# A change to a kernel

A Trainium2 kernel in raw Bass. Each change is traced through the code before it is run; then its result is given, and at the end why.

## The inputs

From the reference program:

~~~python
kernel_name = 'mk_decoder_postln_d1_seqx_r4_c0ace6'
~~~

The reference program's inputs, by name, type and shape:

~~~text
x: float32 [4, 512, 256]
ctx_512: float32 [4, 1024, 128]
L0_attn_Wq: float32 [256, 1024]
L0_attn_Wk: float32 [256, 1024]
L0_attn_Wv: float32 [256, 1024]
L0_attn_Wo: float32 [1024, 256]
L0_attn_bo: float32 [256]
L0_xattn_Wk: float32 [256, 256]
L0_xattn_bk: float32 [256]
L0_xattn_Wq: float32 [256, 256]
L0_xattn_bq: float32 [256]
L0_xattn_Wv: float32 [256, 256]
L0_xattn_bv: float32 [256]
L0_xattn_Wck: float32 [128, 256]
L0_xattn_bck: float32 [256]
L0_xattn_Wcq: float32 [256, 256]
L0_xattn_bcq: float32 [256]
L0_xattn_Wcv: float32 [128, 256]
L0_xattn_bcv: float32 [256]
L0_xattn_Wp: float32 [256, 256]
L0_xattn_bp: float32 [256]
L0_ffn_w1: float32 [1024, 256]
L0_ffn_conv_w: float32 [1024, 1, 3]
L0_ffn_conv_b: float32 [1024]
L0_ffn_w2: float32 [256, 1024]
~~~

## The kernel

This version passes the check below. Parts that the changes do not touch are left out, as marked.

~~~python
from contextlib import ExitStack
import concourse.bass as bass
from concourse import mybir
ALU = mybir.AluOpType
ACT = mybir.ActivationFunctionType
AX = mybir.AxisListType
F32 = mybir.dt.float32
F32R = mybir.dt.float32r
BF16 = mybir.dt.bfloat16
F16 = mybir.dt.float16
P = 128
B, S, D = 4, 512, 256
CTX, CD = 1024, 128
H = 16
TT = S // P
KT = D // P
BANK = 512
HID = 1024
HC = HID // P
GRP = 4
ROUND = 12582912.0
EPS = 1e-5
NEG = -1.0e30
class Signal:
    def __init__(self, sem, per_batch, ahead=0):
        self.sem, self.per_batch, self.ahead = sem, per_batch, ahead
    def wait(self, eng, b, n):
        eng.wait_ge(self.sem, b * self.per_batch + (self.ahead + n))
class Attention:
    def __init__(self, name, dh, keys, causal, lag, ring, by_vector, sem):
        self.name, self.dh, self.keys, self.causal = name, dh, keys, causal
        self.lag, self.ring = lag, ring
        self.scale = dh ** -0.5
        self.wide = dh == 64
        self.kt = keys // P
        self.rows = 2 * dh if self.wide else 3 * dh
        self.vcols = 3 * dh + 1
        self.ocols = dh + 1 if self.wide else 3 * dh + 1
        if causal:
            self.units = [[(0, 0)], [(1, 0), (3, 384)], [(2, 0)]]
            self.widths = [512, 512, 256]
            self.row_units = [[(3, 0, 0), (2, 1, 0), (0, 1, 384)], [(1, 2, 0)]]
            self.row_at = {0: 0, 1: 1}
            self.max_at = 0
            self.neg_at = 0
            self.out_at = 2
        else:
            self.units = [[(j, 0)] for j in range(self.kt)]
            self.widths = [512] * self.kt
            self.row_units = [[(i, 2 * (i % 2), 0)] for i in range(TT)]
            self.row_at = {0: 0, 2: 1, 4: 2, 6: 3}
            self.max_at = 5
            self.neg_at = 5
            self.out_at = 4
        self.U, self.R = len(self.units), len(self.row_units)
        self.by_vector = by_vector
        self.nv = len(by_vector)
        self.np = self.U - self.nv
        self.loads = 7 if self.wide else 3
        U, R = self.U, self.R
        self.loaded = [Signal(sem(f"{name}_loaded{s}"), 4 * 16 * self.loads) for s in range(GRP)]
        self.max_rows = [Signal(sem(f"{name}_max_rows{s}"), 4 * 32) for s in range(GRP)]
        self.row_ready = Signal(sem(f"{name}_row_ready"), H * R)
        self.row_read = Signal(sem(f"{name}_row_read"), H * R, 2)
        self.maxed = Signal(sem(f"{name}_maxed"), H)
        self.max_turned = Signal(sem(f"{name}_max_turned"), H)
        self.negated = Signal(sem(f"{name}_negated"), H)
        self.scored = Signal(sem(f"{name}_scored"), H * U)
        self.exped = Signal(sem(f"{name}_exped"), H * U, 2)
        self.split_v = Signal(sem(f"{name}_split_v"), H * self.nv)
        self.split_p = Signal(sem(f"{name}_split_p"), H * self.np)
        self.summed = Signal(sem(f"{name}_summed"), H * U, ring)
        self.stored = Signal(sem(f"{name}_stored"), H, 2)
    def blocks(self, u):
        out = []
        for j, c in self.units[u]:
            for qt in range(j if self.causal else 0, TT):
                out.append((j, qt, c + (qt - (j if self.causal else 0)) * P))
        return out
def owners(units, who):
    count, out = {}, []
    for n in range(units):
        w = who(n)
        count[w] = count.get(w, 0) + 1
        out.append((w, count[w]))
    return out
def decoder_layer(nc, a, out):
    ctx = ExitStack()
    with ctx:
        def sb(name, shape, dt, scope=ctx):
            return scope.enter_context(nc.sbuf_tensor(name, shape, dt))
        def sem(name):
            return ctx.enter_context(nc.semaphore(name))
        def sig(name, per_batch, ahead=0):
            return Signal(sem(name), per_batch, ahead)
# ... lines 96 to 105 left out
        rows = sb("bias_rows", [P, 4, D], F32)
# ... lines 107 to 122 left out
        osum = sb("osum", [P, 2, TT, 16], F32)
        p_self = sb("p_self", [P, 4, BANK], F32)
        pl_self = sb("pl_self", [P, 4, BANK], F16)
        ks2 = sb("ks2", [P, GRP, S], F32R)
        arena = ExitStack()
        qh, ql, kh, kl = (sb(n, [P, 8, S], F32R, arena) for n in ("qh", "ql", "kh", "kl"))
        arena.close()
        arena = ExitStack()
        y1t = sb("y1t", [P, 8, S], F32, arena)
        arena.close()
        arena = ExitStack()
# ... lines 134 to 138 left out
        stage = sb("stage", [P, 4, 2, S], F32R, arena)
# ... lines 140 to 143 left out
        arena = ExitStack()
# ... lines 145 to 157 left out
        arena = ExitStack()
# ... lines 159 to 173 left out
        v64 = sb("v64", [P, H, TT, 193], BF16, vroom)
# ... lines 175 to 181 left out
        sroom = ExitStack()
        wq, wk, wv = (sb(n, [P, KT, H * 64], F32, sroom) for n in ("wq", "wk", "wv"))
        sroom.close()
        sroom = ExitStack()
        qs1, ks1, qs2 = (sb(n, [P, GRP, S], F32R, sroom) for n in ("qs1", "ks1", "qs2"))
        sroom.close()
        sroom = ExitStack()
        qsd = sb("qsd", [64, GRP, S], F32R, sroom)
        ksd = sb("ksd", [64, GRP, CTX], F32R, sroom)
        sroom.close()
        s_held = sb("s_held", [P, 6 * 1024], F32)
        del s_held
        vs64 = sb("vs64", [P, GRP, TT, 193], BF16)
        vs64_room = vs64
# ... lines 196 to 199 left out
        vs16 = sb("vs16", [P, GRP, CTX // P, 49], BF16, yroom)
        yroom.close()
        y1 = sb("y1", [P, TT, H * 64], F32)
        ps = ctx.enter_context(nc.psum_tensor("ps", [P, 4, BANK], F32))
        ps_s = ctx.enter_context(nc.psum_tensor("ps_s", [P, 2, BANK], F32))
        ps_o = ctx.enter_context(nc.psum_tensor("ps_o", [P, 2, BANK], F32))
        scratch = {n: nc.dram_tensor(f"{n}_stack", (H, 48, c), F32).ap()
                   for n, c in (("q", S), ("k", S), ("cq", S), ("ck", CTX))}
        wide = Attention("wide", 64, S, True, 2, 4, (0,), sem)
        near = Attention("near", 16, S, True, 2, 4, (0,), sem)
        cross = Attention("cross", 16, CTX, False, 4, 8, (1, 4, 7), sem)
        wide.v_src, near.v_src, cross.v_src = v64, v16, vc16
# ... lines 212 to 225 left out
        st_out = [sig(f"st_out{s}", 48 * (3 if s < 2 else 2), 48) for s in range(4)]
# ... lines 227 to 235 left out
        hq_done, out_done = sig("hq_done", 2), sig("out_done", 1)
        block = ctx.enter_context(nc.Block())
        everyone = (wide, near, cross)
        def stacks(k):
            return (qs1, ks1) if k.wide else (qsd, ksd)
        def vslots(k):
            return vs64 if k.wide else vs16
        def probs(k):
            return (p_cross, pl_cross) if k is cross else (p_self, pl_self)
        def ysum(k):
            return y1 if k.wide else (y2 if k is near else y3)
        def upper(t):
            return t.bitcast(BF16).rearrange("p (n two) -> p n two", two=2)[:, :, 1]
        def groups(eng, b, body):
            with eng.Fori(0, H // GRP - 1) as g:
                body(g, eng.snap(b * (H // GRP) + g), False)
            body(H // GRP - 1, eng.snap(b * (H // GRP) + (H // GRP - 1)), True)
        def v_dst(m, part):
            t = vc16 if m < 4 else v16
            at = 2 * (m if m < 4 else m - 4)
            return t[:, :, at:at + 2, 16 * part:16 * part + 16].rearrange("p h t d -> p t h d")
        def v_view(m):
            return vrest[:, m % 2, :].rearrange("p (t h d) -> p t h d", t=2, d=16)
        @block.sync
        def _(eng):
# ... lines 261 to 269 left out
            assert len(setup) == SETUP_LOADS
            for dst, src in setup:
                eng.dma_start(dst, src, allow_slow_non_contiguous=True).then_inc(i_loads, 16)
            def load_group(k, i, g_at, v_at):
                s = i % GRP
                dst = k.loaded[s].sem
                if k.wide:
                    half = slice(64 * (i % 2), 64 * (i % 2) + 64)
                    c = g_at * 2 + i // 2
                    at = bass.ds(c, 1)
                    for to, frm in ((qs1[0:64, s, :], qh), (qs1[64:128, s, :], ql), (qs2[0:64, s, :], qh),
                                    (ks1[0:64, s, :], kh), (ks1[64:128, s, :], kh), (ks2[0:64, s, :], kl)):
                        eng.dma_start(to.bitcast(F32).unsqueeze(1), frm[half, at, :].bitcast(F32)).then_inc(dst, 16)
                else:
                    at = bass.ds(g_at * GRP + i, 1)
                    qn, kn = ("q", "k") if k is near else ("cq", "ck")
                    eng.dma_start(qsd[0:48, s, :].bitcast(F32),
                                  scratch[qn][at].rearrange("a r n -> (a r) n")).then_inc(dst, 16)
                    eng.dma_start(ksd[0:48, s, 0:k.keys].bitcast(F32),
                                  scratch[kn][at].rearrange("a r n -> (a r) n")).then_inc(dst, 16)
                at = bass.ds(g_at * GRP + i, 1)
                eng.dma_start(vslots(k)[:, s, 0:k.kt, :].unsqueeze(1), k.v_src[:, at, :, :]).then_inc(dst, 16)
            def max_row(k, i):
                s = i % GRP
                q, r = (qs2, 64) if k.wide else (qsd, 48)
                for part in range(2):
                    eng.dma_start(q[r + part:r + part + 1, s, :].bitcast(F32).rearrange("o (a n) -> o a n", a=TT),
                                  nm[:, s, part, :].bitcast(F32)).then_inc(k.max_rows[s].sem, 16)
            def attend(k, b):
                for i in range(GRP):
                    load_group(k, i, 0, 0)
                k.negated.wait(eng, b, 1)
                max_row(k, 0)
                def body(g, n, last):
                    neg = [eng.snap(n * GRP + (i + 2)) for i in range(GRP)]
                    done = [eng.snap(n * (GRP * k.U) + (k.ring + (i + 1) * k.U)) for i in range(GRP)]
                    for i in range(GRP):
                        if not last or i < GRP - 1:
                            eng.wait_ge(k.negated.sem, neg[i])
                            max_row(k, i + 1)
                        if not last:
                            eng.wait_ge(k.summed.sem, done[i])
                            eng.nop()
                            load_group(k, i + GRP, g, g)
                groups(eng, b, body)
            with eng.Fori(0, B) as b:
                eng.wait_ge(cross.summed.sem, eng.snap(b * cross.summed.per_batch + cross.ring))
# ... lines 317 to 328 left out
                eng.nop()
                eng.wait_ge(p1_dve.sem, lo)
                eng.nop()
                attend(wide, b)
                sm = eng.snap(b * wide.summed.per_batch + (wide.ring + H * wide.U))
                eng.wait_ge(wide.summed.sem, sm)
                for n, name in (("wxck", "L0_xattn_Wck"), ("wxcv", "L0_xattn_Wcv")):
                    eng.dma_start(wx[n][:], a[name]).then_inc(wx_in.sem, 16)
# ... lines 337 to 340 left out
                for n, (which, c, half) in enumerate(STAGED):
                    s = n % 4
                    eng.wait_ge(st_lo.sem, los[n])
                    parts = (0, 1, 0) if which in ("q", "cq") else (0, 0, 1)
                    for r, part in enumerate(parts):
                        eng.dma_start(scratch[which][8 * c:8 * c + 8, 16 * r:16 * r + 16, half * S:half * S + S],
                                      stage[:, s, part, :].bitcast(F32)).then_inc(st_out[s].sem, 16)
                outs = [eng.snap(b * st_out[s].per_batch + st_out[s].ahead + st_out[s].per_batch) for s in range(4)]
                ucs = eng.snap(b * u_c.per_batch + (u_c.ahead + 6))
                for s in range(4):
                    eng.wait_ge(st_out[s].sem, outs[s])
                    eng.nop()
                eng.wait_ge(u_c.sem, ucs)
                eng.nop()
                attend(near, b)
                sm = eng.snap(b * near.summed.per_batch + (near.ring + H * near.U))
                eng.wait_ge(near.summed.sem, sm)
                eng.nop()
                attend(cross, b)
            eng.wait_ge(y_out.sem, y_out.ahead + B * 16)
        @block.tensor
        def _(eng):
            eng.wait_ge(i_sums, 2)
            eng.wait_ge(i_consts, CONSTS)
            eng.matmul(ps[:, 0, 0:2], ones[:, :], wsum[:, :], start=True, stop=True).then_inc(i_total, 1)
            for n in range(8):
                if n == 0:
# ... lines 368 to 381 left out
            def free(b, own, n, act, dve):
                if n >= 4:
                    who, count = own[n - 4]
                    (act if who == "act" else dve).wait(eng, b, count)
            def turn(bank, src, n=4):
                for j in range(n):
                    mm = eng.transpose(bank[:, j * P:(j + 1) * P], src(j), ident[:, :])
                return mm
            def attend(k, b):
                q, kk = stacks(k)
                vs = vslots(k)
                pr, pl = probs(k)
                U, R = k.U, k.R
                def row_unit(n, i, r):
                    if r == 0:
                        eng.wait_ge(k.loaded[i % GRP].sem, (n + (i // GRP + 1)) * (16 * k.loads))
                    eng.wait_ge(k.row_read.sem, n * (GRP * R) + (i * R + r - 1 + k.row_read.ahead))
                    s = i % GRP
                    for qt, bank, c in k.row_units[r]:
                        spans = [(0, P * (qt + 1))] if k.causal else [(0, BANK), (BANK, BANK)]
                        for x, (k0, w) in enumerate(spans):
                            mm = eng.matmul(ps[:, bank + x, c:c + w], q[0:k.rows, s, qt * P:(qt + 1) * P],
                                            kk[0:k.rows, s, k0:k0 + w], start=True, stop=True)
                        if k.causal:
                            mm = eng.matmul(ps[:, bank, c + qt * P:c + (qt + 1) * P], identb[:, :], mask_q[:, :],
                                            start=False, stop=True, skip_group_check=True)
                    mm.then_inc(k.row_ready.sem, 1)
                def turn_max(n, i):
                    eng.wait_ge(k.maxed.sem, n * GRP + (i + 1))
                    if k.causal:
                        dst = ps[0:TT, 3, 0:P]
                    else:
                        eng.wait_ge(k.stored.sem, n * GRP + (i - 1 + k.stored.ahead))
                        dst = ps_o[0:TT, i % 2, 384:384 + P]
                    eng.transpose(dst, mx[:, i % GRP, :], ident[:, :]).then_inc(k.max_turned.sem, 1)
                def score(n, i, u):
                    if u == 0:
                        eng.wait_ge(k.max_rows[i].sem, (n + 1) * 32)
                    eng.wait_ge(k.exped.sem, n * (GRP * U) + (i * U + u - 1 + k.exped.ahead))
                    bank = (i * U + u) % 2
                    for j, c in k.units[u]:
                        q0 = j * P if k.causal else 0
                        w = S - q0
                        dst = ps_s[:, bank, c:c + w]
                        if k.wide:
                            eng.matmul(dst, ks1[:, i, j * P:(j + 1) * P], qs1[:, i, q0:S], start=True, stop=False)
                            mm = eng.matmul(dst, ks2[0:66, i, j * P:(j + 1) * P], qs2[0:66, i, q0:S],
                                            start=False, stop=True)
                        else:
                            mm = eng.matmul(dst, ksd[0:50, i, j * P:(j + 1) * P], qsd[0:50, i, q0:S],
                                            start=True, stop=True)
                        if k.causal:
                            mm = eng.matmul(ps_s[:, bank, c:c + P], identb[:, :], mask_k[:, :],
                                            start=False, stop=True, skip_group_check=True)
                    mm.then_inc(k.scored.sem, 1)
                def weigh(n, i, u):
# ... lines 438 to 440 left out
                    else:
                        at = [x for x in range(U) if x not in k.by_vector].index(u)
                        eng.wait_ge(k.split_p.sem, n * (GRP * k.np) + (i * k.np + at + 1))
                    if u == 0:
                        eng.wait_ge(k.stored.sem, n * GRP + (i - 1 + k.stored.ahead))
# ... lines 446 to 469 left out
                turn_max(n0, 0)
                def body(g, n, last):
                    for t in range(GRP * U + k.lag):
                        i, u = divmod(t, U)
                        if t < GRP * U:
                            score(n, i, u)
                            if u == k.max_at and k.causal and (not last or i < GRP - 1):
                                turn_max(n, i + 1)
                            if u in k.row_at and (not last or i < 2):
                                row_unit(n, i + 2, k.row_at[u])
                        if t >= k.lag:
                            weigh(n, (t - k.lag) // U, (t - k.lag) % U)
                        if t < GRP * U and u == k.max_at and not k.causal and (not last or i < GRP - 1):
                            turn_max(n, i + 1)
# ... lines 484 to 486 left out
            with eng.Fori(0, B) as b:
# ... lines 488 to 511 left out
                for n in range(N2):
                    free(b, own2, n, p2_act, p2_dve)
                    bank = ps[:, n % 4, :]
                    if n < 8:
                        if n == 0:
                            wide.stored.wait(eng, b, H)
                        mm = turn(bank, lambda t, n=n: y1[:, t, n * P:(n + 1) * P])
                    elif n < 10:
# ... lines 520 to 566 left out
                attend(near, b)
                near.stored.wait(eng, b, H)
                attend(cross, b)
                for n in range(N3):
# ... lines 571 to 615 left out
        def _(eng):
# ... lines 617 to 619 left out
            for n in range(8):
# ... lines 621 to 624 left out
                else:
                    dst = w2t[:, 2 * (n - 4):2 * (n - 4) + 2, :].rearrange("p c n -> p (c n)")
                eng.activation(dst, src, ACT.Copy).then_inc(i_kept, 1)
            def attend(k, b):
                pr, _ = probs(k)
                def body(g, n, last):
                    for i in range(GRP):
                        for u in range(k.U):
                            t = i * k.U + u
                            w = k.widths[u]
                            eng.wait_ge(k.scored.sem, n * (GRP * k.U) + (t + 1))
                            eng.wait_ge(k.summed.sem, n * (GRP * k.U) + (t + 1))
                            eng.activation(pr[:, t % k.ring, 0:w], ps_s[:, t % 2, 0:w], ACT.Exp, scale=k.scale)\
                               .then_inc(k.exped.sem, 1)
                groups(eng, b, body)
            def norm_sd(b, n):
                ln_var.wait(eng, b, n)
                eng.activation(sd[:, :], mv[:, :, 1], ACT.Sqrt, bias=eps[:, 0:1]).then_inc(ln_sd.sem, 1)
            with eng.Fori(0, B) as b:
                for n in range(2):
                    p1.wait(eng, b, n + 1)
                    eng.activation(xt[:, n, :], ps[:, n, :], ACT.Copy).then_inc(p1_act.sem, 1)
                def v_mid(v):
                    p1_dve.wait(eng, b, v + 1)
                    t, half = divmod(v, 2)
                    eng.activation(v64[:, 8 * half:8 * half + 8, t, 65:129],
                                   r1[:, v % 2, :].rearrange("p (h d) -> p h d", d=64), ACT.Copy).then_inc(v_b.sem, 1)
                for v in range(8):
                    p1.wait(eng, b, 3 + v)
# ... lines 654 to 660 left out
                for n in range(16):
                    p1.wait(eng, b, 11 + n)
                    c, which = divmod(n, 2)
                    eng.activation((kh if which else qh)[:, c, :], ps[:, (n + 10) % 4, :], ACT.Copy)\
                       .then_inc(qk_hi.sem, 1)
                attend(wide, b)
                for n in (0, 2, 4, 6):
                    p2.wait(eng, b, n + 1)
                    eng.activation(y1t[:, n, :], ps[:, n % 4, :], ACT.Copy).then_inc(p2_act.sem, 1)
                for n in (10, 11):
                    p2.wait(eng, b, n + 1)
                    eng.activation(ct[:, (n - 10) * S:(n - 9) * S], ps[:, n % 4, :], ACT.Copy).then_inc(p2_act.sem, 1)
                def stage_hi(m, n):
                    which, c, half = STAGED[m]
                    p2.wait(eng, b, n + 1)
                    st_out[m % 4].wait(eng, b, 48 * (m // 4))
                    eng.activation(stage[:, m % 4, 0, :], ps[:, n % 4, :], ACT.Identity,
                                   bias=cols[:, COLS[which], c:c + 1]).then_inc(st_hi.sem, 1)
                def v_parts(m):
                    if m < 6:
                        u_f.wait(eng, b, m + 1)
                        eng.activation(v_dst(m, 0), v_view(m), ACT.Copy).then_inc(u_a.sem, 1)
                    if m:
                        u_r.wait(eng, b, m)
                        eng.activation(v_dst(m - 1, 1), v_view(m - 1), ACT.Copy).then_inc(u_b.sem, 1)
                norm_sd(b, 1)
                for m in range(4):
# ... lines 688 to 690 left out
                for n in (20, 21):
                    p2.wait(eng, b, n + 1)
                    eng.activation(xt[:, n - 20, :], ps[:, n % 4, :], ACT.Copy).then_inc(p2_act.sem, 1)
                for m in range(4):
                    stage_hi(4 + m, 22 + m)
# ... lines 696 to 701 left out
                for n in (0, 1):
                    p3.wait(eng, b, n + 1)
                    eng.activation(xt[:, n, :], ps[:, n % 4, :], ACT.Copy).then_inc(p3_act.sem, 1)
                norm_sd(b, 2)
                for n in (4, 5):
# ... lines 707 to 709 left out
                p3.wait(eng, b, 7)
                eng.activation(tokscale[:, :], ps[:, 2, :], ACT.Copy).then_inc(p3_act.sem, 1)
                def silu(c):
                    conved.wait(eng, b, c + 1)
                    eng.activation(ht[:, c, :], conv[:, c % 2, :], ACT.Silu).then_inc(silued.sem, 1)
                    silued.wait(eng, b, c + 1)
                    maxed.wait(eng, b, c - 1)
                    eng.activation(habs[:, c % 2, :], ht[:, c, :], ACT.Abs).then_inc(absed.sem, 1)
# ... lines 718 to 724 left out
                p3.wait(eng, b, 17)
                eng.activation(tokscale[:, :], ps[:, 0, :], ACT.Copy).then_inc(p3_act.sem, 1)
                norm_sd(b, 3)
                out_done.wait(eng, b, 1)
# ... lines 729 to 731 left out
        def _(eng):
            for k in everyone:
                eng.sem_inc(k.row_read.sem, k.row_read.ahead)
                eng.sem_inc(k.stored.sem, k.stored.ahead)
            eng.sem_inc(maxed.sem, maxed.ahead)
            eng.memset(eps[:, :], EPS)
            eng.memset(ks2[64:96, :, :].bitcast(F32), 1.0)
            eng.drain()
            eng.wait_ge(i_loads, 16 * SETUP_LOADS)
            for n, w in enumerate((w1n, w2n)):
                eng.tensor_reduce(wsum[:, n:n + 1], w[:].rearrange("p c n -> p (c n)"), AX.X, ALU.add,
                                  apply_absolute_value=True).then_inc(i_sums, 1)
            eng.wait_ge(i_total, 1)
            eng.tensor_scalar(wscale[:, :], ps[:, 0, 0:2], 1.0 / (HID * D), 1e-5, ALU.mult, ALU.max)
# ... lines 746 to 748 left out
            for n, (w, q) in enumerate(((w1n, w1q), (w2n, w2q))):
# ... lines 750 to 752 left out
                eng.drain()
                eng.tensor_scalar(q[:], w[:], ROUND, None, ALU.subtract).then_inc(i_wq, 1)
            def attend(k, b):
                pr, pl = probs(k)
                U, R = k.U, k.R
                y = ysum(k)
                def row_max(n, i, r):
                    eng.wait_ge(k.row_ready.sem, n * (GRP * R) + (i * R + r + 1))
                    for qt, bank, c in k.row_units[r]:
                        w = P * (qt + 1) if k.causal else CTX
                        src = ps[:, bank:bank + 2, :].rearrange("p a n -> p (a n)") if not k.causal else ps[:, bank, :]
                        op = eng.tensor_reduce(mx[:, i % GRP, qt:qt + 1], src[:, c:c + w], AX.X, ALU.max)
                    op.then_inc(k.row_read.sem, 1)
                    if r == R - 1:
                        eng.drain().then_inc(k.maxed.sem, 1)
                def negate(n, i):
                    eng.wait_ge(k.max_turned.sem, n * GRP + (i + 1))
                    src = ps[0:TT, 3, 0:P] if k.causal else ps_o[0:TT, i % 2, 384:384 + P]
                    s = i % GRP
                    eng.tensor_scalar(nm[:, s, 0, :], src, -1.0, None, ALU.mult)
                    eng.drain()
                    eng.scalar_tensor_tensor(out=nm[:, s, 1, :], in0=src, scalar=-1.0,
                                             in1=nm[:, s, 0, :].bitcast(F32), op0=ALU.mult, op1=ALU.subtract)\
                       .then_inc(k.negated.sem, 1)
                def split(n, i, u):
                    t = i * U + u
                    w = k.widths[u]
                    eng.wait_ge(k.exped.sem, n * (GRP * U) + (t + 1 + k.exped.ahead))
                    s = t % k.ring
                    eng.tensor_tensor(pl[:, s, 0:w], pr[:, s, 0:w], upper(pr[:, s, 0:w]), ALU.subtract)\
                       .then_inc(k.split_v.sem, 1)
                def store(g, n, i):
# ... lines 785 to 789 left out
                                          AX.X, ALU.add)
                    eng.drain()
                    src = o[:, :, 0:64] if k.wide else osum[:, i % 2, :, :]
                    h = g * GRP + i
                    eng.tensor_tensor(y[:, :, bass.ds(h * k.dh, k.dh)], src,
                                      rec[:, i % 2, :].unsqueeze(2).broadcast_to([P, TT, k.dh]), ALU.mult)\
                       .then_inc(k.stored.sem, 1)
# ... lines 797 to 800 left out
                negate(n0, 0)
                def body(g, n, last):
                    for i in range(GRP):
                        for u in range(U):
                            if u == k.neg_at and k.causal and (not last or i < GRP - 1):
                                negate(n, i + 1)
                            if u in k.row_at and (not last or i < 2):
                                row_max(n, i + 2, k.row_at[u])
                            if u in k.by_vector:
                                split(n, i, u)
                            if u == k.out_at and i:
                                store(g, n, i - 1)
                            if u == k.neg_at and not k.causal and (not last or i < GRP - 1):
                                negate(n, i + 1)
                    store(g, n, GRP - 1)
# ... lines 816 to 830 left out
            def scales(src, n, out_scale):
                eng.tensor_scalar(mc[:, :], src, 1e-5, None, ALU.max)
                eng.drain()
                eng.reciprocal(inv[:, :], mc[:, :])
                eng.tensor_scalar(out_scale[:, :], mc[:, :], wscale[:, n:n + 1], 1.0 / 127.0, ALU.mult, ALU.mult)
                eng.drain()
                eng.tensor_scalar(inv[:, :], inv[:, :], 127.0, None, ALU.mult)
                eng.drain()
            with eng.Fori(0, B) as b:
                for v in range(8):
# ... lines 841 to 843 left out
                    eng.tensor_tensor(r1[:, v % 2, :].rearrange("p (h d) -> p h d", d=64),
                                      ps[:, (v + 2) % 4, :].rearrange("p (h d) -> p h d", d=64),
                                      v64[:, 8 * half:8 * half + 8, t, 0:64], ALU.subtract).then_inc(p1_dve.sem, 1)
                for n in range(16):
                    qk_hi.wait(eng, b, n + 1)
                    c, which = divmod(n, 2)
                    hi, lo = (kh, kl) if which else (qh, ql)
                    eng.tensor_tensor(lo[:, c, :], ps[:, (n + 10) % 4, :], hi[:, c, :].bitcast(F32), ALU.subtract)\
                       .then_inc(p1_dve.sem, 1)
                attend(wide, b)
                eng.memset(ksd[32:64, :, :].bitcast(F32), 1.0)
                for n in (1, 3, 5, 7):
                    p2.wait(eng, b, n + 1)
                    eng.tensor_copy(y1t[:, n, :], ps[:, n % 4, :]).then_inc(p2_dve.sem, 1)
                x_bo.wait(eng, b, 1)
                for n in (8, 9):
                    p2.wait(eng, b, n + 1)
                    eng.tensor_tensor(x1[:, 2 * (n - 8):2 * (n - 8) + 2, :],
# ... lines 862 to 865 left out
                def stage_lo(m, n):
                    which, c, half = STAGED[m]
                    st_hi.wait(eng, b, m + 1)
                    eng.scalar_tensor_tensor(out=stage[:, m % 4, 1, :], in0=ps[:, n % 4, :],
                                             scalar=cols[:, COLS[which], c:c + 1],
                                             in1=stage[:, m % 4, 0, :].bitcast(F32), op0=ALU.add,
                                             op1=ALU.subtract).then_inc(p2_dve.sem, 1)
                    eng.drain().then_inc(st_lo.sem, 1)
                def v_rest(m, n):
                    p2.wait(eng, b, n + 1)
                    u_c.wait(eng, b, m - 1)
                    eng.tensor_tensor(vrest[:, m % 2, :].rearrange("p (t d) -> p t d", t=2),
                                      ps[:, n % 4, :].rearrange("p (t d) -> p t d", t=2),
                                      rows[:, 3 if m < 4 else 2, :].unsqueeze(1).broadcast_to([P, 2, D]), ALU.add)\
                       .then_inc(p2_dve.sem, 1)
                    eng.drain().then_inc(u_f.sem, 1)
                    u_a.wait(eng, b, m + 1)
                    eng.tensor_tensor(v_view(m), v_view(m), v_dst(m, 0), ALU.subtract).then_inc(u_r.sem, 1)
                for m in range(4):
                    stage_lo(m, 12 + m)
# ... lines 886 to 916 left out
                eng.drain()
                eng.tensor_scalar(xq[:], tq[:], ROUND, None, ALU.subtract).then_inc(xq_done.sem, 1)
                for t in range(TT):
                    op = eng.tensor_scalar(diag[:, t, :], ident[:, :], d1[:, t:t + 1], None, ALU.mult)
                op.then_inc(diag_done.sem, 1)
                def convolve(c):
                    mid.wait(eng, b, c + 1)
                    for tap, at in ((0, 0), (2, 2)):
                        op = eng.scalar_tensor_tensor(out=conv[:, c % 2, :], in0=hpad[:, c % 3, at:at + S],
                                                      scalar=convw[:, c, tap:tap + 1], in1=conv[:, c % 2, :],
                                                      op0=ALU.mult, op1=ALU.add)
                        if tap == 0:
                            eng.drain()
                    op.then_inc(conved.sem, 1)
                def largest(c):
                    absed.wait(eng, b, c + 1)
                    if c == 0:
                        eng.tensor_copy(hmax[:, :], habs[:, 0, :])
                    else:
                        eng.tensor_tensor(hmax[:, :], hmax[:, :], habs[:, c % 2, :], ALU.max)
                    eng.drain().then_inc(maxed.sem, 1)
# ... lines 938 to 978 left out
        def _(eng):
# ... lines 980 to 995 left out
            def attend(k, b):
                pr, pl = probs(k)
                def body(g, n, last):
                    for i in range(GRP):
                        for u in range(k.U):
                            if u in k.by_vector:
                                continue
                            t = i * k.U + u
                            w = k.widths[u]
                            s = t % k.ring
                            eng.wait_ge(k.exped.sem, n * (GRP * k.U) + (t + 1 + k.exped.ahead))
                            eng.tensor_tensor(pl[:, s, 0:w], pr[:, s, 0:w], upper(pr[:, s, 0:w]), ALU.subtract)\
                               .then_inc(k.split_p.sem, 1)
                groups(eng, b, body)
# ... lines 1010 to 1013 left out
            with eng.Fori(0, B) as b:
                for v in range(8):
                    v_b.wait(eng, b, v + 1)
                    t, half = divmod(v, 2)
                    eng.tensor_tensor(v64[:, 8 * half:8 * half + 8, t, 129:193],
                                      r1[:, v % 2, :].rearrange("p (h d) -> p h d", d=64),
                                      v64[:, 8 * half:8 * half + 8, t, 65:129], ALU.subtract).then_inc(v_c.sem, 1)
                    if v == 0:
                        eng.memset(v64[:, :, :, 64:65], 1.0)
# ... lines 1023 to 1035 left out
SETUP_LOADS = 13
CONSTS = 1
STAGED = [("ck", 0, 0), ("ck", 0, 1), ("ck", 1, 0), ("ck", 1, 1), ("q", 0, 0), ("k", 0, 0), ("q", 1, 0),
          ("k", 1, 0), ("cq", 0, 0), ("cq", 1, 0)]
COLS = {"q": 0, "k": 1, "cq": 2, "ck": 3}
_INS = ['x', 'ctx_512', 'L0_attn_Wq', 'L0_attn_Wk', 'L0_attn_Wv', 'L0_attn_Wo', 'L0_attn_bo', 'L0_xattn_Wk',
# ... lines 1042 to 1044 left out
def kernel(**inputs):
# ... lines 1046 to 1050 left out
    for name in _INS:
        x = np.ascontiguousarray(inputs[name])
        arrays[f"in_{name}"] = x
        aps[name] = nc.dram_tensor(f"in_{name}", x.shape, mybir.dt.from_np(x.dtype), kind="ExternalInput").ap()
    out = nc.dram_tensor("out_y", (B, S, D), F32, kind="ExternalOutput").ap()
# ... lines 1056 to 1059 left out
~~~

## The check

Each version is built for the chip and then run in the instruction-level simulator with its race detector on. The run must end, and the outputs must be finite and agree with the reference within bounds. A version can fail by a data race, a semaphore race, a deadlock, NaN or inf, wrong values, a read of memory that it has not written, or a refusal by the build. The simulator fills memory that was never written with NaN and refuses most reads of bytes that still belong to an earlier tile.

## Change 1, to the kernel above

~~~diff
--- before.py
+++ after.py
@@ -17,10 +17,12 @@
 BANK = 512
 HID = 1024
 HC = HID // P
+KL, QH, QL, KH = range(4)
 GRP = 4
 ROUND = 12582912.0
 EPS = 1e-5
 NEG = -1.0e30
+MAX_ROW = 96
 class Signal:
     def __init__(self, sem, per_batch, ahead=0):
         self.sem, self.per_batch, self.ahead = sem, per_batch, ahead
@@ -33,7 +35,7 @@
         self.scale = dh ** -0.5
         self.wide = dh == 64
         self.kt = keys // P
-        self.rows = 2 * dh if self.wide else 3 * dh
+        self.rows = 2 * dh if self.wide else MAX_ROW
         self.vcols = 3 * dh + 1
         self.ocols = dh + 1 if self.wide else 3 * dh + 1
         if causal:
@@ -56,7 +58,7 @@
         self.by_vector = by_vector
         self.nv = len(by_vector)
         self.np = self.U - self.nv
-        self.loads = 7 if self.wide else 3
+        self.loads = 4 if self.wide else 2
         U, R = self.U, self.R
         self.loaded = [Signal(sem(f"{name}_loaded{s}"), 4 * 16 * self.loads) for s in range(GRP)]
         self.max_rows = [Signal(sem(f"{name}_max_rows{s}"), 4 * 32) for s in range(GRP)]
@@ -123,9 +125,8 @@
         osum = sb("osum", [P, 2, TT, 16], F32)
         p_self = sb("p_self", [P, 4, BANK], F32)
         pl_self = sb("pl_self", [P, 4, BANK], F16)
-        ks2 = sb("ks2", [P, GRP, S], F32R)
         arena = ExitStack()
-        qh, ql, kh, kl = (sb(n, [P, 8, S], F32R, arena) for n in ("qh", "ql", "kh", "kl"))
+        qk = sb("qk", [P, 8, 4, S], F32R, arena)
         arena.close()
         arena = ExitStack()
         y1t = sb("y1t", [P, 8, S], F32, arena)
@@ -183,13 +184,12 @@
         wq, wk, wv = (sb(n, [P, KT, H * 64], F32, sroom) for n in ("wq", "wk", "wv"))
         sroom.close()
         sroom = ExitStack()
-        qs1, ks1, qs2 = (sb(n, [P, GRP, S], F32R, sroom) for n in ("qs1", "ks1", "qs2"))
+        qk1, qk2 = (sb(n, [P, GRP, 2, S], F32R, sroom) for n in ("qk1", "qk2"))
         sroom.close()
         sroom = ExitStack()
-        qsd = sb("qsd", [64, GRP, S], F32R, sroom)
-        ksd = sb("ksd", [64, GRP, CTX], F32R, sroom)
+        qkd = sb("qkd", [P, GRP, S + CTX], F32R, sroom)
         sroom.close()
-        s_held = sb("s_held", [P, 6 * 1024], F32)
+        s_held = sb("s_held", [P, 8 * 1024], F32)
         del s_held
         vs64 = sb("vs64", [P, GRP, TT, 193], BF16)
         vs64_room = vs64
@@ -203,8 +203,8 @@
         ps = ctx.enter_context(nc.psum_tensor("ps", [P, 4, BANK], F32))
         ps_s = ctx.enter_context(nc.psum_tensor("ps_s", [P, 2, BANK], F32))
         ps_o = ctx.enter_context(nc.psum_tensor("ps_o", [P, 2, BANK], F32))
-        scratch = {n: nc.dram_tensor(f"{n}_stack", (H, 48, c), F32).ap()
-                   for n, c in (("q", S), ("k", S), ("cq", S), ("ck", CTX))}
+        near_stack = nc.dram_tensor("near_stack", (H, 48, 2 * S), F32).ap()
+        cross_stack = nc.dram_tensor("cross_stack", (H, 48, S + CTX), F32).ap()
         wide = Attention("wide", 64, S, True, 2, 4, (0,), sem)
         near = Attention("near", 16, S, True, 2, 4, (0,), sem)
         cross = Attention("cross", 16, CTX, False, 4, 8, (1, 4, 7), sem)
@@ -236,8 +236,10 @@
         hq_done, out_done = sig("hq_done", 2), sig("out_done", 1)
         block = ctx.enter_context(nc.Block())
         everyone = (wide, near, cross)
-        def stacks(k):
-            return (qs1, ks1) if k.wide else (qsd, ksd)
+        def q_rows(k, s, rows, lo, hi):
+            return qk1[rows, s, 0, lo:hi] if k.wide else qkd[rows, s, lo:hi]
+        def k_rows(k, s, rows, lo, hi):
+            return qk1[rows, s, 1, lo:hi] if k.wide else qkd[rows, s, S + lo:S + hi]
         def vslots(k):
             return vs64 if k.wide else vs16
         def probs(k):
@@ -270,34 +272,29 @@
             assert len(setup) == SETUP_LOADS
             for dst, src in setup:
                 eng.dma_start(dst, src, allow_slow_non_contiguous=True).then_inc(i_loads, 16)
-            def load_group(k, i, g_at, v_at):
-                s = i % GRP
-                dst = k.loaded[s].sem
+            def load_head(k, s, g):
+                done = k.loaded[s].sem
                 if k.wide:
-                    half = slice(64 * (i % 2), 64 * (i % 2) + 64)
-                    c = g_at * 2 + i // 2
-                    at = bass.ds(c, 1)
-                    for to, frm in ((qs1[0:64, s, :], qh), (qs1[64:128, s, :], ql), (qs2[0:64, s, :], qh),
-                                    (ks1[0:64, s, :], kh), (ks1[64:128, s, :], kh), (ks2[0:64, s, :], kl)):
-                        eng.dma_start(to.bitcast(F32).unsqueeze(1), frm[half, at, :].bitcast(F32)).then_inc(dst, 16)
+                    half, c = slice(64 * (s // 2), 64 * (s // 2) + 64), bass.ds(2 * g + s % 2, 1)
+                    at = bass.ds(g * GRP + (2 * (s % 2) + s // 2), 1)
+                    for to, frm in ((qk1[0:64, s], qk[half, c, QH::2, :]), (qk1[64:128, s], qk[half, c, QL:, :]),
+                                    (qk2[0:64, s], qk[half, c, KL:QL, :])):
+                        eng.dma_start(to.bitcast(F32).unsqueeze(1), frm.bitcast(F32)).then_inc(done, 16)
                 else:
-                    at = bass.ds(g_at * GRP + i, 1)
-                    qn, kn = ("q", "k") if k is near else ("cq", "ck")
-                    eng.dma_start(qsd[0:48, s, :].bitcast(F32),
-                                  scratch[qn][at].rearrange("a r n -> (a r) n")).then_inc(dst, 16)
-                    eng.dma_start(ksd[0:48, s, 0:k.keys].bitcast(F32),
-                                  scratch[kn][at].rearrange("a r n -> (a r) n")).then_inc(dst, 16)
-                at = bass.ds(g_at * GRP + i, 1)
-                eng.dma_start(vslots(k)[:, s, 0:k.kt, :].unsqueeze(1), k.v_src[:, at, :, :]).then_inc(dst, 16)
-            def max_row(k, i):
-                s = i % GRP
-                q, r = (qs2, 64) if k.wide else (qsd, 48)
+                    at = bass.ds(g * GRP + s, 1)
+                    stack = near_stack if k is near else cross_stack
+                    eng.dma_start(qkd[0:48, s, 0:S + k.keys].bitcast(F32),
+                                  stack[at].rearrange("a r n -> (a r) n")).then_inc(done, 16)
+                eng.dma_start(vslots(k)[:, s, 0:k.kt, :].unsqueeze(1), k.v_src[:, at, :, :]).then_inc(done, 16)
+            def max_row(k, s):
                 for part in range(2):
-                    eng.dma_start(q[r + part:r + part + 1, s, :].bitcast(F32).rearrange("o (a n) -> o a n", a=TT),
+                    r = slice(MAX_ROW + part, MAX_ROW + part + 1)
+                    to = qk2[r, s, 1, :] if k.wide else qkd[r, s, 0:S]
+                    eng.dma_start(to.bitcast(F32).rearrange("o (a n) -> o a n", a=TT),
                                   nm[:, s, part, :].bitcast(F32)).then_inc(k.max_rows[s].sem, 16)
             def attend(k, b):
-                for i in range(GRP):
-                    load_group(k, i, 0, 0)
+                for s in range(GRP):
+                    load_head(k, s, 0)
                 k.negated.wait(eng, b, 1)
                 max_row(k, 0)
                 def body(g, n, last):
@@ -306,11 +303,11 @@
                     for i in range(GRP):
                         if not last or i < GRP - 1:
                             eng.wait_ge(k.negated.sem, neg[i])
-                            max_row(k, i + 1)
+                            max_row(k, (i + 1) % GRP)
                         if not last:
                             eng.wait_ge(k.summed.sem, done[i])
                             eng.nop()
-                            load_group(k, i + GRP, g, g)
+                            load_head(k, i, g + 1)
                 groups(eng, b, body)
             with eng.Fori(0, B) as b:
                 eng.wait_ge(cross.summed.sem, eng.snap(b * cross.summed.per_batch + cross.ring))
@@ -341,10 +338,12 @@
                 for n, (which, c, half) in enumerate(STAGED):
                     s = n % 4
                     eng.wait_ge(st_lo.sem, los[n])
-                    parts = (0, 1, 0) if which in ("q", "cq") else (0, 0, 1)
-                    for r, part in enumerate(parts):
-                        eng.dma_start(scratch[which][8 * c:8 * c + 8, 16 * r:16 * r + 16, half * S:half * S + S],
-                                      stage[:, s, part, :].bitcast(F32)).then_inc(st_out[s].sem, 16)
+                    stack = near_stack if which in ("q", "k") else cross_stack
+                    first = half * S + (S if which in ("k", "ck") else 0)
+                    lo_at = 2 if which in ("q", "cq") else 1
+                    for r in range(3):
+                        eng.dma_start(stack[8 * c:8 * c + 8, 16 * r:16 * r + 16, first:first + S],
+                                      stage[:, s, int(r == lo_at), :].bitcast(F32)).then_inc(st_out[s].sem, 16)
                 outs = [eng.snap(b * st_out[s].per_batch + st_out[s].ahead + st_out[s].per_batch) for s in range(4)]
                 ucs = eng.snap(b * u_c.per_batch + (u_c.ahead + 6))
                 for s in range(4):
@@ -388,7 +387,6 @@
                     mm = eng.transpose(bank[:, j * P:(j + 1) * P], src(j), ident[:, :])
                 return mm
             def attend(k, b):
-                q, kk = stacks(k)
                 vs = vslots(k)
                 pr, pl = probs(k)
                 U, R = k.U, k.R
@@ -400,8 +398,8 @@
                     for qt, bank, c in k.row_units[r]:
                         spans = [(0, P * (qt + 1))] if k.causal else [(0, BANK), (BANK, BANK)]
                         for x, (k0, w) in enumerate(spans):
-                            mm = eng.matmul(ps[:, bank + x, c:c + w], q[0:k.rows, s, qt * P:(qt + 1) * P],
-                                            kk[0:k.rows, s, k0:k0 + w], start=True, stop=True)
+                            mm = eng.matmul(ps[:, bank + x, c:c + w], q_rows(k, s, slice(0, k.rows), qt * P, (qt + 1) * P),
+                                            k_rows(k, s, slice(0, k.rows), k0, k0 + w), start=True, stop=True)
                         if k.causal:
                             mm = eng.matmul(ps[:, bank, c + qt * P:c + (qt + 1) * P], identb[:, :], mask_q[:, :],
                                             start=False, stop=True, skip_group_check=True)
@@ -419,16 +417,18 @@
                         eng.wait_ge(k.max_rows[i].sem, (n + 1) * 32)
                     eng.wait_ge(k.exped.sem, n * (GRP * U) + (i * U + u - 1 + k.exped.ahead))
                     bank = (i * U + u) % 2
+                    rows = slice(0, MAX_ROW + 2)
                     for j, c in k.units[u]:
                         q0 = j * P if k.causal else 0
                         w = S - q0
                         dst = ps_s[:, bank, c:c + w]
                         if k.wide:
-                            eng.matmul(dst, ks1[:, i, j * P:(j + 1) * P], qs1[:, i, q0:S], start=True, stop=False)
-                            mm = eng.matmul(dst, ks2[0:66, i, j * P:(j + 1) * P], qs2[0:66, i, q0:S],
+                            eng.matmul(dst, qk1[:, i, 1, j * P:(j + 1) * P], qk1[:, i, 0, q0:S],
+                                       start=True, stop=False)
+                            mm = eng.matmul(dst, qk2[rows, i, 0, j * P:(j + 1) * P], qk2[rows, i, 1, q0:S],
                                             start=False, stop=True)
                         else:
-                            mm = eng.matmul(dst, ksd[0:50, i, j * P:(j + 1) * P], qsd[0:50, i, q0:S],
+                            mm = eng.matmul(dst, k_rows(k, i, rows, j * P, (j + 1) * P), q_rows(k, i, rows, q0, S),
                                             start=True, stop=True)
                         if k.causal:
                             mm = eng.matmul(ps_s[:, bank, c:c + P], identb[:, :], mask_k[:, :],
@@ -661,7 +661,7 @@
                 for n in range(16):
                     p1.wait(eng, b, 11 + n)
                     c, which = divmod(n, 2)
-                    eng.activation((kh if which else qh)[:, c, :], ps[:, (n + 10) % 4, :], ACT.Copy)\
+                    eng.activation(qk[:, c, KH if which else QH, :], ps[:, (n + 10) % 4, :], ACT.Copy)\
                        .then_inc(qk_hi.sem, 1)
                 attend(wide, b)
                 for n in (0, 2, 4, 6):
@@ -735,7 +735,6 @@
                 eng.sem_inc(k.stored.sem, k.stored.ahead)
             eng.sem_inc(maxed.sem, maxed.ahead)
             eng.memset(eps[:, :], EPS)
-            eng.memset(ks2[64:96, :, :].bitcast(F32), 1.0)
             eng.drain()
             eng.wait_ge(i_loads, 16 * SETUP_LOADS)
             for n, w in enumerate((w1n, w2n)):
@@ -790,7 +789,7 @@
                                           AX.X, ALU.add)
                     eng.drain()
                     src = o[:, :, 0:64] if k.wide else osum[:, i % 2, :, :]
-                    h = g * GRP + i
+                    h = g * GRP + (2 * (i % 2) + i // 2 if k.wide else i)
                     eng.tensor_tensor(y[:, :, bass.ds(h * k.dh, k.dh)], src,
                                       rec[:, i % 2, :].unsqueeze(2).broadcast_to([P, TT, k.dh]), ALU.mult)\
                        .then_inc(k.stored.sem, 1)
@@ -847,14 +846,18 @@
                 for n in range(16):
                     qk_hi.wait(eng, b, n + 1)
                     c, which = divmod(n, 2)
-                    hi, lo = (kh, kl) if which else (qh, ql)
-                    eng.tensor_tensor(lo[:, c, :], ps[:, (n + 10) % 4, :], hi[:, c, :].bitcast(F32), ALU.subtract)\
+                    if n == 14:
+                        eng.memset(qk2[64:96].bitcast(F32), 0.0)
+                        eng.memset(qk2[96:128, :, 0, :].bitcast(F32), 1.0)
+                    eng.tensor_tensor(qk[:, c, KL if which else QL, :], ps[:, (n + 10) % 4, :],
+                                      qk[:, c, KH if which else QH, :].bitcast(F32), ALU.subtract)\
                        .then_inc(p1_dve.sem, 1)
                 attend(wide, b)
-                eng.memset(ksd[32:64, :, :].bitcast(F32), 1.0)
                 for n in (1, 3, 5, 7):
                     p2.wait(eng, b, n + 1)
                     eng.tensor_copy(y1t[:, n, :], ps[:, n % 4, :]).then_inc(p2_dve.sem, 1)
+                eng.memset(qkd[0:96].bitcast(F32), 0.0)
+                eng.memset(qkd[96:128, :, S:S + CTX].bitcast(F32), 1.0)
                 x_bo.wait(eng, b, 1)
                 for n in (8, 9):
                     p2.wait(eng, b, n + 1)
~~~

### Trace

1. Hunks in order.
- Constants `KL, QH, QL, KH = range(4)` and `MAX_ROW = 96`; `rows` for near and cross goes 48 → 96.
- `loads` goes 7 → 4 and 3 → 2.
- `ks2` goes. `qh/ql/kh/kl` become `qk` [P, 8, 4, S].
- `qs1, ks1, qs2` become `qk1, qk2`; `qsd, ksd` become `qkd` [P, 4, 1536]; `s_held` grows.
- Four DRAM stacks become `near_stack` and `cross_stack`.
- `stacks` becomes `q_rows`/`k_rows`.
- Sync: `load_head`, `max_row`, and the staged stores.
- Tensor: operands of `row_unit` and `score`.
- Scalar: destination of the hi copy.
- Vector: `ks2` memset removed; head index in `store`; memsets of `qk2` at n == 14; `qkd` memsets moved and widened.

2. Space. `qk` is 8·4·512·4 = 65536 bytes, the same as four buffers of 16384. `qk1` and `qk2` are 4·2·512·4 = 16384 each, 32768 together. `qkd` is 4·1536·4 = 24576, and `wq, wk, wv` are 3·8192 = 24576. `s_held` is 8·1024·4 = 32768, so it covers the largest member. The removed `ks2` gave back 8192 and `s_held` took 8192, so the printed total is unchanged.

3. Wide operand contents. `QH::2` on an extent of 4 selects 1 and 3, that is QH and KH, so `qk1[0:64, s]` holds q = qh, k = kh. `QL:` selects 2 and 3, so rows 64:128 hold q = ql, k = kh. `KL:QL` selects 0 and 1, so `qk2[0:64]` holds slot 0 = kl, slot 1 = qh. Score uses `qk1[:, i, 1, ...]` against `qk1[:, i, 0, ...]`, giving kh·qh + kh·ql, and `qk2` slot 0 against slot 1, giving kl·qh. The old program had the same three products. Each DMA is [64,1,2,512] on both sides after `unsqueeze(1)`. Partitions come from dim 0 only, as the Trainium skill (DMA: Bandwidth & Descriptors) demands for an SBUF side.

4. Do the slots carry the head that V and the output expect? Slot s reads half s // 2 of chunk 2g + s % 2, which is head 4g + 2(s % 2) + s // 2. Slots 0..3 at g = 0: chunk 0 low = head 0; chunk 1 low = 2; chunk 0 high = 1; chunk 1 high = 3. V uses `at = g * GRP + (2 * (s % 2) + s // 2)`: 0, 2, 1, 3. `store` uses `g * GRP + (2 * (i % 2) + i // 2 if k.wide else i)`: 0, 2, 1, 3. At g = 3 the heads are 12, 14, 13, 15. Near and cross keep s and i. All three agree.

5. Loop indices on sync. Before the loop `load_head(k, s, 0)` fills four slots. In body g, i, `load_head(k, i, g + 1)`: g = 0 loads group 1, g = 2 loads group 3, and the last body loads none. Old `g*2 + (i+4)//2` equalled chunk 2(g+1) + i//2, the same group. `max_row(k, (i + 1) % GRP)` gives 1, 2, 3, 0, as the old internal `s = i % GRP` did.

6. Semaphore counts. Wide issues three q/k loads and one V load per head: 4·16 = 64, and the tensor wait is a multiple of `16 * k.loads` = 64. Near and cross issue 1 + 1: 32. Four groups per batch give 256 and 128, matching `4 * 16 * self.loads`. Each wait asks for the full sum of the slot's loads, and the next load of that slot is held back by `summed`, so no later increment can fill an earlier wait. Max rows still make 32 per head, and staged stores still make 3·16 = 48.

7. Is every byte of `qk2[0:98]` written before `score`? Rows 0:64 come by DMA, both slots. Rows 64:96 come from `memset(qk2[64:96], 0.0)`, both slots. Rows 96:98 of slot 0 come from the ones memset over 96:128. Rows 96:98 of slot 1 come from `max_row`, awaited by `max_rows[i]`. The contribution is 1·(row 96) + 1·(row 97), as with the old rows 64 and 65. The zero rows meet zeros, so no NaN enters.

8. Does the `qk2` memset run over weights that are still read? `qk2` sits at bytes 16384..32768 of the room, over `wv` (16384..24576). Projection order is p1 units 1-2, then V units 3-10, then Q/K from 11. At n = 14 vector has passed `qk_hi.wait(eng, b, 15)`, and scalar had passed p1 count 25. MATMULs complete in program order per the Trainium skill (TensorE: Matmul & The Clock Gate), so every V matmul is finished. Q/K units 14 and 15 still read `wq` and `wk`, at bytes 0..16384, which the memset does not touch.

9. Is that memset ordered before the DMAs and matmuls? It precedes the n = 14 and n = 15 subtractions, which increment `p1_dve`. Sync runs `eng.wait_ge(p1_dve.sem, lo)` before `attend(wide, b)`; the definition of `lo` is left out. The first loads overwrite the `wk` bytes that unit n = 15 reads, in the old layout too, so `lo` likely includes n = 15. The VectorE queue is strict FIFO, and the later increments follow the memset. The DMAs write rows 0:64 and 96:98 slot 1, neither of which the memset touches. Tensor reaches the memset rows only after `loaded`, which follows that wait.

10. `qkd` and its memsets. Row units read rows 0:96: 0:48 loaded, 48:96 zero. Score reads 0:98: q rows 96 and 97 from `max_row`, k rows 96:98 ones over S:1536, enough for both 512 and 1024 keys. The zero memset of rows 0:96 must land before the first near load. Sync first waits for `st_lo`, which `eng.drain().then_inc(st_lo.sem, 1)` raises later in vector's program, so the memset is complete. Against the past, vector has finished the wide stores, and the p2 waits come after `attend(wide)` on tensor, so no `qk1`/`qk2` read is outstanding. The move past four `y1t` copies adds no wait cycle: those copies wait for p2 counts up to 8, and p2 needs nothing from this memset.

11. Partition legality of the memsets: starts at 64 (32 rows), 96 (32 rows) and 0 (96 rows), all SBUF and F32 views of F32R. The matmul operands both start at partition 0 with 96, 98 or 128 rows, within the array.

12. Staged stores. For q, `lo_at = 2` gives hi, hi, lo; for k, `lo_at = 1` gives hi, lo, hi. Row products are qh·kh, qh·kl, ql·kh, the old set in another order. `first`: q 0; k 512; cq 0; ck half 0 at 512 and half 1 at 1024, ending at 1536. Columns match `S + lo`. Reloading [48, 1024] or [48, 1536] matches `0:S + k.keys`. Stores of q and k into one tensor cover disjoint columns, and the three r stores cover disjoint rows.

13. Slot reuse by merged DMA. Near group 1 of slot 0 overwrites q and k together after `summed` reaches 4 + 3 = 7 at n = 0, when head 0's last weigh is done, so its scores are done. Cross uses 8 + 8 = 16. `attend(cross)` starts after the full near sum, so its first `qkd` loads are safe. `max_row` touches rows 96:98 while row units read only 0:96.

14. Arena overlap. The element order inside `qk` changed from plane-major to chunk-major. `y1t` now lies over chunks 0 and 1, and is written after wide attention, whose last loads finished before its scores. The remaining arena members are partly left out, so lifetimes across batches cannot be compared byte by byte. Vector reads `qk[:, c, KH or QH]` after `qk_hi`, the same bytes that scalar wrote.

15. Names. Printed uses of `qs1, ks1, qs2, ks2, qsd, ksd, qh, kl, scratch, stacks` are all replaced. Local `rows` in `score` shadows the bias buffer only there, where the bias is not used. Parts of `attend` and `store` are left out.

16. Weighing. Layout, head permutation, counts and initialised rows all close. The riskiest new access is the `qk2` memset over `wv` at n == 14, closed by `qk_hi.wait(eng, b, n + 1)` with in-order matmuls. The residual risk is an unseen arena neighbour, or an indexing form such as `QH::2` beside `bass.ds`. The forecast is that the version passes.

Verdict before the run: it passes the check (chance of passing: 87 in 100).

### Result

The version passed the check.

## Why change 1 passed

A near version deadlocked:

~~~text
DeadlockException: Deadlock detected!
simulate(): machine quiescent with 9 timeline(s) still parked — deadlock:
  Core 0: PE waits for SP, SP waits for PE.
  The program has branches, so an instruction said to be still to come may never run.
  Core 0: PE is stuck at I-947 (RegisterAlu, just before kernel.py:405): wide_loaded0 (Sem100) is 64 and must be >= 128. SP I-102 (DMACopy, kernel.py:283) adds 16 on each pass of its loop, and SP is stuck in that loop at I-6436; 7 more instructions would add to it.
[cut]
~~~

From that version to this one (the hunks that bear on the fault; 2 others are left out):

~~~diff
--- before.py
+++ after.py
@@ -273,22 +273,18 @@
             for dst, src in setup:
                 eng.dma_start(dst, src, allow_slow_non_contiguous=True).then_inc(i_loads, 16)
-            def load_pair(k, pair, g):
-                done = k.loaded[pair].sem
-                slots = slice(2 * pair, 2 * pair + 2)
+            def load_head(k, s, g):
+                done = k.loaded[s].sem
                 if k.wide:
-                    half = slice(64 * pair, 64 * pair + 64)
-                    for to, frm in ((qk1[0:64, slots], qk[half, bass.ds(2 * g, 2), QH::2, :]),
-                                    (qk1[64:128, slots], qk[half, bass.ds(2 * g, 2), QL:, :]),
-                                    (qk2[0:64, slots], qk[half, bass.ds(2 * g, 2), KL:QL, :])):
-                        eng.dma_start(to.bitcast(F32), frm.bitcast(F32)).then_inc(done, 16)
-                    heads = v64[:].rearrange("p (a two) t d -> p two a (t d)", two=2)[:, pair, bass.ds(2 * g, 2), :]
-                    eng.dma_start(vs64[:, slots].rearrange("p s t d -> p s (t d)"), heads).then_inc(done, 16)
+                    half, c = slice(64 * (s // 2), 64 * (s // 2) + 64), bass.ds(2 * g + s % 2, 1)
+                    at = bass.ds(g * GRP + (2 * (s % 2) + s // 2), 1)
+                    for to, frm in ((qk1[0:64, s], qk[half, c, QH::2, :]), (qk1[64:128, s], qk[half, c, QL:, :]),
+                                    (qk2[0:64, s], qk[half, c, KL:QL, :])):
+                        eng.dma_start(to.bitcast(F32).unsqueeze(1), frm.bitcast(F32)).then_inc(done, 16)
                 else:
-                    at = bass.ds(g * GRP + 2 * pair, 2)
+                    at = bass.ds(g * GRP + s, 1)
                     stack = near_stack if k is near else cross_stack
-                    eng.dma_start(qkd[0:48, slots, 0:S + k.keys].bitcast(F32),
-                                  stack[at].rearrange("a r n -> r a n")).then_inc(done, 16)
-                    eng.dma_start(vs16[:, slots, 0:k.kt, :].rearrange("p s t d -> p s (t d)"),
-                                  k.v_src[:, at, :, :].rearrange("p s t d -> p s (t d)")).then_inc(done, 16)
+                    eng.dma_start(qkd[0:48, s, 0:S + k.keys].bitcast(F32),
+                                  stack[at].rearrange("a r n -> (a r) n")).then_inc(done, 16)
+                eng.dma_start(vslots(k)[:, s, 0:k.kt, :].unsqueeze(1), k.v_src[:, at, :, :]).then_inc(done, 16)
             def max_row(k, s):
                 for part in range(2):
@@ -309,8 +305,8 @@
                             eng.wait_ge(k.negated.sem, neg[i])
                             max_row(k, (i + 1) % GRP)
-                        if not last and i % 2:
+                        if not last:
                             eng.wait_ge(k.summed.sem, done[i])
                             eng.nop()
-                            load_pair(k, i // 2, g + 1)
+                            load_head(k, i, g + 1)
                 groups(eng, b, body)
             with eng.Fori(0, B) as b:
@@ -396,6 +392,6 @@
                 U, R = k.U, k.R
                 def row_unit(n, i, r):
-                    if r == 0 and i % 2 == 0:
-                        eng.wait_ge(k.loaded[i % GRP // 2].sem, (n + (i // GRP + 1)) * (16 * k.loads))
+                    if r == 0:
+                        eng.wait_ge(k.loaded[i % GRP].sem, (n + (i // GRP + 1)) * (16 * k.loads))
                     eng.wait_ge(k.row_read.sem, n * (GRP * R) + (i * R + r - 1 + k.row_read.ahead))
                     s = i % GRP
~~~

The tightest place is the refill of slot 0 for the next group. Wide has U = 3 and lag 2, and PE issues in program order. At t = 6 (i = 2, u = 0), `row_unit(n, i + 2, ...)` needs head 4 in slot 0, so it waits for `loaded[0]` at 128. In this version SP refills slot 0 after `done[0]` = 4 + 3 = 7. Head 0's last weigh (unit 2) is issued at t = 4, so the refill does not depend on anything after t = 6. Head 5 is needed at t = 9 and head 1's last weigh comes at t = 7. Each slot has its own semaphore and refill.

The near version refilled by pair, under `if not last and i % 2`. SP therefore waited for `done[1]` = 4 + 6 = 10. Before t = 6 PE has issued only weighs 0 to 3, so `summed` stands at 8; unit 5's weigh comes at t = 7, behind the blocked `row_unit`. The message shows this on PE's side: "wide_loaded0 (Sem100) is 64 and must be >= 128", with PE and SP waiting for each other. SP's own wait is cut, so `summed` is likely its semaphore. By the same count cross would block too: row unit at t = 16, head 1's last weigh at t = 19 (not run). The deciding rule is program order in the code: a wait must not need work issued behind it.

On a chip. No chip run of this version is shown, and a pass in the simulator leaves that open.

The trace in hindsight. The forecast was right. One detail is false: step 8 says that Q/K units 14 and 15 still read `wq` and `wk` at the memset, but the p1 count of 25 that it cites is unit 14's own completion, so only unit 15 can still be reading; the conclusion holds. Steps 4, 6 and 7 decided values, counts and initialised rows. Step 13 computed the right threshold, "4 + 3 = 7", but used it only for overwrite safety; no step set the refill against the PE position that waits for it, which is where the near version broke. Step 10 asked about a wait cycle only for the moved memset. Step 9 rested on the left-out definition of `lo`, step 14 on left-out arena members. In the simulator the pass settles those and the `QH::2` indexing doubt of step 16.

To carry over. When a change alters how many ring slots one load or semaphore covers, take the first prefetch that waits for a refill and check that the last release it needs is issued earlier on the same queue, counting the software-pipeline lag.
